# A change to a kernel

A Trainium2 kernel in Tile for eight cores. Each change is traced through the code before it is run; then its result is given, and at the end why.

## The kernel

This version passes the check below. Parts that the changes do not touch are left out, as marked.

~~~python
import concourse.bass as bass
from concourse import mybir
F32 = mybir.dt.float32
BF = mybir.dt.bfloat16
ALU = mybir.AluOpType
ACT = mybir.ActivationFunctionType
AX = mybir.AxisListType
GROUPS = [list(range(8))]
NSA, NSB, NSC = 3.4375, -4.78125, 2.03125
LR0 = -4.600165843963623
KW, EW, DT, SW = 368, 992, 1984, 2240
MESH = ("core_a", "core_b", "hbm")
def dbg(name, ap):
    pass
def input_shard_spec():
    return {
        "L0_attn_x": (MESH, None, None),
        "L0_c": (MESH, None),
        "L0_ffn_w_gate": (MESH, None, None),
        "L0_ffn_w_up": (MESH, None, None),
        "L0_ffn_w_down": (MESH, None, None),
    }
def kernel(tc, ins, outs):
    nc = tc.nc
    V, S, G, T, Y = nc.vector, nc.scalar, nc.gpsimd, nc.tensor, nc.sync
    out = outs[0]
    pid = nc.vector.partition_id()
    from contextlib import ExitStack
    ctx = ExitStack()
    C = ctx.enter_context(tc.sbuf_pool(name="const", bufs=1))
    def ct(shape, dt, name):
        return C.tile(shape, dt, name=name, tag=name)
    xt = ct([128, 4, 256], BF, "xt")
    for b in range(2):
        Y.dma_start(out=xt[64 * b:64 * b + 64], in_=ins["L0_attn_x"][b].rearrange("(i c) d -> c i d", c=64))
    cT = ct([128, 2, 2], BF, "cT")
    for b in range(2):
        S.dma_start(out=cT[:, :, b], in_=ins["L0_c"][b].rearrange("(k p) -> p k", p=128), allow_slow_non_contiguous=True)
    EV = ctx.enter_context(tc.sbuf_pool(name="every", bufs=2))
    wmod = EV.tile([128, 2, 1536], BF, name="wmod", tag="ev", bufs=2)
    S.dma_start(out=wmod[:], in_=ins["L0_wmod"][:, :].rearrange("(k p) m -> p k m", p=128))
    actx = ExitStack()
    W = actx.enter_context(tc.sbuf_pool(name="stage", bufs=1))
    def at(shape, dt, name, bufs=1):
        return W.tile(shape, dt, name=name, tag=name, bufs=bufs)
    wqkv = at([128, 2, 768], BF, "wqkv")
    Y.dma_start(out=wqkv[:], in_=ins["L0_attn_W_qkv"][:, :].rearrange("(k p) m -> p k m", p=128))
    wlr = ct([128, 2, 6], BF, "wlr")
    S.dma_start(out=wlr[:], in_=ins["L0_attn_W_lr"][:, :].rearrange("(k p) m -> p k m", p=128))
    blr = ct([128, 6], BF, "blr")
    S.dma_start(out=blr[:], in_=ins["L0_attn_b_lr"][:].partition_broadcast(128))
    wn = {}
    for w in range(3):
        wn[w] = ct([128, 2, 128], BF, f"w{w}n")
        Y.dma_start(out=wn[w][:], in_=ins[f"L0_attn_w{w}"][:, :, :].rearrange("h p m -> p h m"))
    wp = ct([128, 2, 256], BF, "wp")
    S.dma_start(out=wp[:], in_=ins["L0_attn_W_proj"][:, :].rearrange("(h p) m -> p h m", p=128))
    onw = ct([128, 1], BF, "onw")
    S.dma_start(out=onw[:], in_=ins["L0_attn_onorm_w"][:].unsqueeze(1), allow_slow_non_contiguous=True)
    gwn = ct([64, 256], BF, "gwn")
    S.dma_start(out=gwn[:], in_=ins["L0_ffn_gate_w"][:, :])
    shn = W.tile([128, 2, 3, 256], BF, name="shn")
    for j, src in enumerate(("L0_ffn_sh_gate", "L0_ffn_sh_up")):
        S.dma_start(out=shn[:, j, 0:2], in_=ins[src][0:256, :].rearrange("(r p) d -> p r d", p=128))
        S.dma_start(out=shn[0:96, j, 2], in_=ins[src][256:352, :])
    shdn = W.tile([128, 2, 352], BF, name="shdn")
    S.dma_start(out=shdn[:], in_=ins["L0_ffn_sh_down"][:, :].rearrange("(h p) f -> p h f", p=128))
    idb = ct([128, 128], BF, "idb")
    G.memset(idb[:], 0.0)
    G.affine_select(out=idb[:], in_=idb[:], compare_op=ALU.not_equal, fill=1.0, base=0, pattern=[[-1, 128]], channel_multiplier=1)
    bdo = ct([128, 128], BF, "bdo")
    G.memset(bdo[:], 0.0)
    G.memset(bdo[0:64, 0:64], 1.0)
    G.memset(bdo[64:128, 64:128], 1.0)
    bdof = ct([128, 128], F32, "bdof")
    G.tensor_copy(out=bdof[:], in_=bdo[:])
    mLT = ct([128, 128], BF, "mLT")
    G.memset(mLT[:], 1.0)
    G.affine_select(out=mLT[:], in_=mLT[:], compare_op=ALU.is_gt, fill=0.0, base=0, pattern=[[1, 128]], channel_multiplier=-1)
    mBL = ct([128, 128], BF, "mBL")
    G.memset(mBL[:], 0.0)
    G.memset(mBL[0:64, 64:128], 1.0)
    mLE = ct([128, 128], BF, "mLE")
    G.tensor_tensor(out=mLE[:], in0=bdo[:], in1=mBL[:], op=ALU.add)
    ones = ct([128, 128], BF, "ones")
    G.memset(ones[:], 1.0)
    aI = ct([128, 512], BF, "aI")
    for j in range(4):
        G.tensor_scalar(out=aI[:, j * 128:j * 128 + 128], in0=idb[:], scalar1=NSA, scalar2=None, op0=ALU.mult)
    bI = ct([128, 128], BF, "bI")
    G.tensor_scalar(out=bI[:], in0=idb[:], scalar1=NSB, scalar2=None, op0=ALU.mult)
    half = ct([128, 64], F32, "half")
    G.memset(half[:], 0.5)
    mhalf = ct([128, 64], F32, "mhalf")
    G.memset(mhalf[:], -0.5)
    iota = ct([128, 32], F32, "iota")
    G.iota(out=iota[:], pattern=[[1, 32]], base=0, channel_multiplier=0, allow_small_or_imprecise_dtypes=True)
    mask4 = ct([128, 4], F32, "mask4")
    G.memset(mask4[:], 0.0)
    for j in range(4):
        G.memset(mask4[32 * j:32 * j + 32, j:j + 1], 1.0)
    ltab = ct([128, 8, 8], F32, "ltab")
    G.memset(ltab[:], 0.0)
    for r in range(8):
        if r:
            G.memset(ltab[:, r, 0:r], 1.0)
    modb = ct([128, 6, 256], F32, "modb")
    qkvT, qkn, LL, Kst = {}, {}, {}, {}
    lr = ct([128, 4, 2, 3], F32, "lr")
    x1 = ct([128, 4, 256], F32, "x1")
    h2 = ct([128, 4, 256], BF, "h2")
    h2T = ct([128, 2, 512], BF, "h2T")
    lg = ct([128, 4, 64], F32, "lg")
    sel = ct([128, 4, 64], BF, "sel")
    mx = ct([128, 4, 8], F32, "mx")
    K = actx.enter_context(tc.sbuf_pool(name="work", bufs=1))
    def wt(shape, dt, name, bufs=1):
        return K.tile(shape, dt, name=name, tag=name, bufs=bufs)
    pctx = ExitStack()
    PS = pctx.enter_context(tc.psum_pool(name="psA", bufs=1))
    def pG(name):
        return PS.tile([128, 3, 128], F32, name=name, tag="G", bufs=4)
    def pS(shape, dt, name):
        return PS.tile(shape, dt, name=name, tag="S", bufs=1)
    def pO_(shape, dt, name):
        return PS.tile(shape, dt, name=name, tag="O", bufs=1)
    def pC(shape, dt, name):
        return PS.tile(shape, dt, name=name, tag="C", bufs=2)
    def mm(o, l, r, start=True, stop=True):
        T.matmul(o, l, r, start=start, stop=stop, skip_group_check=True)
    cs = ct([128, 2, 2], F32, "cs")
    S.activation(out=cs[:], in_=cT[:], func=ACT.Sigmoid)
    cf = ct([128, 2, 2], F32, "cf")
    V.tensor_tensor(out=cf[:], in0=cs[:], in1=cT[:], op=ALU.mult)
    chl = [ct([128, 2, 2], BF, "chi"), ct([128, 2, 2], BF, "clo")]
    V.tensor_copy(out=chl[0][:], in_=cf[:])
    V.tensor_tensor(out=chl[1][:], in0=cf[:], in1=chl[0][:], op=ALU.subtract)
    csb = K.tile([128, 2, 2, 128], BF, name="csb", tag="sqq", bufs=1)
    for q in range(2):
        for b in range(2):
            V.tensor_copy(out=csb[:, q, :, 64 * b:64 * b + 64], in_=chl[q][:, :, b:b + 1].to_broadcast([128, 2, 64]))
    for j in range(3):
        pm = pS([128, 512], F32, "pm")
        for q in range(2):
            for k in range(2):
                mm(pm[:], csb[:, q, k, :], wmod[:, k, 512 * j:512 * j + 512], start=(q + k == 0), stop=(q + k == 2))
        S.copy(out=modb[:, 2 * j:2 * j + 2, :].rearrange("p a b -> p (a b)"), in_=pm[:])
    for j in (1, 4):
        V.tensor_scalar(out=modb[:, j], in0=modb[:, j], scalar1=1.0, scalar2=None, op0=ALU.add)
    sgn = K.tile([128, 256], F32, name="sgn", tag="t0", bufs=1)
    for j in (2, 5):
        V.tensor_scalar(out=sgn[:], in0=modb[:, j], scalar1=0.0, scalar2=2.0, op0=ALU.is_ge, op1=ALU.mult)
        V.scalar_tensor_tensor(out=modb[:, j], in0=modb[:, j], scalar=-1.0, in1=modb[:, j], op0=ALU.mult, op1=ALU.max)
        V.tensor_scalar(out=modb[:, j], in0=modb[:, j], scalar1=0.25, scalar2=None, op0=ALU.max)
        V.scalar_tensor_tensor(out=modb[:, j], in0=sgn[:], scalar=-1.0, in1=modb[:, j], op0=ALU.add, op1=ALU.mult)
    def layernorm(src, sh, sc, out_ap, tag, lo=None, E=None):
        st = wt([128, 6], F32, "st", 2)
        V.bn_stats(out=st[:], in_=src)
        mv = wt([128, 2], F32, "mv", 2)
        V.bn_aggr(out=mv[:], in_=st[:])
        ve = wt([128, 1], F32, "ve", 2)
        V.tensor_scalar(out=ve[:], in0=mv[:, 1:2], scalar1=1e-5, scalar2=None, op0=ALU.add)
        rs = wt([128, 1], F32, "rs", 2)
        G.tensor_tensor(out=rs[:], in0=ve[:], in1=mhalf[:, 0:1], op=ALU.pow)
        z = wt([128, 256], F32, "z", 2)
        V.tensor_scalar(out=z[:], in0=src, scalar1=mv[:, 0:1], scalar2=rs[:, 0:1], op0=ALU.subtract, op1=ALU.mult)
        if lo is None:
            V.tensor_tensor(out=z[:], in0=z[:], in1=modb[:, sc], op=ALU.mult)
            V.tensor_tensor(out=out_ap, in0=z[:], in1=modb[:, sh], op=ALU.add)
        else:
            E.tensor_tensor(out=z[:], in0=z[:], in1=modb[:, sc], op=ALU.mult)
            E.tensor_tensor(out=z[:], in0=z[:], in1=modb[:, sh], op=ALU.add)
            S.copy(out=out_ap, in_=z[:])
            E.tensor_tensor(out=lo, in0=z[:], in1=out_ap, op=ALU.subtract)
    R = wt([128, 2, 2, 3, 128], BF, "R", bufs=3)
    pw = pS([128, 2, 128], BF, "pw")
    for h in range(2):
        T.transpose(pw[:, h], wn[1][:, h, :], idb[:])
    for b in range(2):
        G.tensor_copy(out=R[:, :, b, 0], in_=wn[0][:])
        G.tensor_copy(out=R[:, :, b, 1], in_=wn[2][:])
        V.tensor_copy(out=R[:, :, b, 2], in_=pw[:])
    V.tensor_scalar(out=wp[:], in0=wp[:], scalar1=onw[:, 0:1], scalar2=None, op0=ALU.mult)
    wl2 = ct([128, 2, 2, 3], BF, "wl2")
    bl2 = ct([128, 2, 3], F32, "bl2")
    wv = wlr[:].rearrange("p k (i h) -> p k h i", h=2)
    bv = blr[:].rearrange("p (i h) -> p h i", h=2)
    for k in range(2):
        V.tensor_copy(out=wl2[:, k, :, 0:2], in_=wv[:, k, :, 0:3:2])
        V.tensor_copy(out=wl2[:, k, :, 2:3], in_=wv[:, k, :, 1:2])
    V.tensor_scalar(out=bl2[:, :, 0:2], in0=bv[:, :, 0:3:2], scalar1=LR0, scalar2=None, op0=ALU.add)
    V.tensor_scalar(out=bl2[:, :, 2:3], in0=bv[:, :, 1:2], scalar1=LR0, scalar2=None, op0=ALU.add)
    h1T = at([128, 2, 512], BF, "h1T")
    def stageA(ci):
        h1 = wt([128, 256], BF, "h1", 2)
        layernorm(xt[:, ci], 0, 1, h1[:], "l1")
        pt = pS([128, 2, 128], BF, "pt")
        for k in range(2):
            T.transpose(pt[:, k], h1[:, 128 * k:128 * k + 128], idb[:])
        S.copy(out=h1T[:, :, 128 * ci:128 * ci + 128], in_=pt[:])
        pl = pS([128, 6], F32, "pl")
        for k in range(2):
            mm(pl[:], h1T[:, k, 128 * ci:128 * ci + 128], wl2[:, k].rearrange("p h i -> p (h i)"), start=(k == 0), stop=(k == 1))
        V.tensor_tensor(out=lr[:, ci].rearrange("p h i -> p (h i)"), in0=pl[:], in1=bl2[:].rearrange("p h i -> p (h i)"), op=ALU.add)
    Kbuf = [at([128, 2, 3, 128], BF, f"Kst{q}") for q in range(2)]
    for q in range(2):
        G.memset(Kbuf[q][:], 0.0)
    def stageB(ci):
        qkvT[ci] = at([128, 6, 128], BF, "qkvT", 3)
        qkn[ci] = at([128, 6, 128], BF, "qkn", 2)
        LL[ci] = at([128, 2, 3, 128], BF, "LL", 2)
        Kst[ci] = Kbuf[ci % 2]
        pq = [pS([128, 4, 128], F32, "pq0"), pS([128, 2, 128], F32, "pq1")]
        sg = wt([128, 6, 128], F32, "sgq")
        for p, a, b in ((pq[0], 0, 4), (pq[1], 4, 6)):
            for k in range(2):
                mm(p[:].rearrange("p a b -> p (a b)"), h1T[:, k, 128 * ci:128 * ci + 128], wqkv[:, k, 128 * a:128 * b], start=(k == 0), stop=(k == 1))
            S.activation(out=sg[:, a:b], in_=p[:], func=ACT.Sigmoid)
        qk = qkn[ci]
        V.tensor_tensor(out=sg[:, 0:4], in0=pq[0][:], in1=sg[:, 0:4], op=ALU.mult)
        V.tensor_tensor(out=qk[:, 4:6], in0=pq[1][:], in1=sg[:, 4:6], op=ALU.mult)
        sq = wt([128, 4, 128], F32, "sqq")
        G.tensor_tensor(out=sq[:], in0=sg[:, 0:4], in1=sg[:, 0:4], op=ALU.mult)
        n = wt([128, 4], F32, "qn", 2)
        V.reduce_sum(out=n[:], in_=sq[:], axis=AX.X)
        G.tensor_tensor(out=n[:], in0=n[:], in1=half[:, 0:4], op=ALU.pow)
        V.tensor_scalar(out=n[:], in0=n[:], scalar1=1e-5, scalar2=None, op0=ALU.add)
        V.reciprocal(out=n[:], in_=n[:])
        V.tensor_tensor(out=qk[:, 0:4], in0=sg[:, 0:4], in1=n[:].unsqueeze(2).to_broadcast([128, 4, 128]), op=ALU.mult)
        pt = pS([128, 6, 128], BF, "pt6")
        for j in range(6):
            T.transpose(pt[:, j], qk[:, j], idb[:])
        S.copy(out=qkvT[ci][:], in_=pt[:])
        pg = pS([128, 4, 128], F32, "pgs")
        for j in range(4):
            mm(pg[:, j], qkvT[ci][:, 2 + j], qkvT[ci][:, 2 + j])
        for b in range(2):
            sl = slice(64 * b, 64 * b + 64)
            S.copy(out=Kst[ci][sl, :, 0:2, sl], in_=pg[sl, 0:2, sl].unsqueeze(2).to_broadcast([64, 2, 2, 64]))
            S.copy(out=Kst[ci][sl, :, 2, sl], in_=pg[sl, 2:4, sl])
    def stageB2(ci):
        for h in range(2):
            dg = wt([128, 3, 128], BF, "dg")
            G.tensor_tensor(out=dg[:], in0=idb[:].unsqueeze(1).to_broadcast([128, 3, 128]),
                            in1=lr[:, ci, h].unsqueeze(2).to_broadcast([128, 3, 128]), op=ALU.mult)
            pll = pS([128, 3, 128], F32, "pll")
            mm(pll[:].rearrange("p a b -> p (a b)"), bdo[:], dg[:].rearrange("p a b -> p (a b)"))
            for j in range(3):
                S.activation(out=LL[ci][:, h, j], in_=pll[:, j], func=ACT.Copy, scale=lr[:, ci, h, j:j + 1])
    stageA(0)
    stageB(0)
    for ci in range(1, 4):
        stageA(ci)
    lrf = lr[:].rearrange("p a b c -> p (a b c)")
    S.activation(out=lrf, in_=lrf, func=ACT.Softplus)
    stageB2(0)
    def norms(h, Rt, scl):
        sq = wt([128, 2, 3, 128], BF, "sqn", 2)
        V.tensor_tensor(out=sq[:], in0=Rt[:, h], in1=Rt[:, h], op=ALU.mult)
        pn = pC([128, 4], F32, "pn")
        for i in range(2):
            for b in range(2):
                mm(pn[:, 2 * i + b:2 * i + b + 1], sq[:, b, i, :], ones[:, 0:1])
        n6 = wt([128, 6], F32, "nn6", 2)
        V.reduce_sum(out=n6[:, 4:6], in_=sq[:, :, 2], axis=AX.X)
        if scl is None:
            V.tensor_copy(out=n6[:, 0:4], in_=pn[:])
        else:
            V.tensor_tensor(out=n6[:, 0:4], in0=pn[:], in1=scl, op=ALU.mult)
        return n6
    w0n = ct([128, 2, 6], F32, "w0n")
    for h in range(2):
        n6 = norms(h, R, None)
        G.tensor_tensor(out=w0n[:, h], in0=n6[:], in1=half[:, 0:6], op=ALU.pow)
    def flat(ap):
        return ap.rearrange("p a b -> p (a b)")
    def step(ci, R, sig):
        D = {}
# ... lines 279 to 293 left out
        for h in range(2):
# ... lines 295 to 348 left out
            MT = wt([128, 3, 128], BF, f"MT{h}")
# ... lines 350 to 354 left out
        for h in range(2):
# ... lines 356 to 369 left out
            d["dn"] = dn
        def cp(h, dst, src, sc=None):
            if sc is None:
                S.copy(out=dst, in_=src)
            else:
                S.activation(out=dst, in_=src, func=ACT.Copy, scale=sc)
# ... lines 376 to 384 left out
        for h in range(2):
# ... lines 386 to 389 left out
            d["L1"] = K.tile([128, 3, 128], BF, name=f"L1{h}", tag=f"T3{h}", bufs=1)
            cp(h, d["L1"][:], pL[:])
        for h in range(2):
# ... lines 393 to 396 left out
            d["NT"] = K.tile([128, 3, 128], BF, name=f"NT{h}", tag=f"Kd{h}", bufs=1)
            cp(h, d["NT"][:], pNT[:], NSC)
        def vfill(p, h, l):
            mm(flat(p[:, 0:2]), l, flat(st[h]["dn"][:, 0:2]), start=True, stop=False)
            mm(p[:, 2], l, qkn[ci][:, 4 + h], start=False, stop=False)
        def Vv(h, j):
            return st[h]["dn"][:, j] if j < 2 else qkn[ci][:, 4 + h]
        def Uu(h, j):
            return qkn[ci][:, 2 + h] if j < 2 else st[h]["dn"][:, 2]
        for h in range(2):
# ... lines 407 to 411 left out
            d["W1"] = K.tile([128, 3, 128], BF, name=f"W1{h}", tag=f"cM{h}", bufs=1)
            cp(h, d["W1"][:], pW[:], 1.0 / NSC)
        for h in range(2):
# ... lines 415 to 419 left out
            d["TV"] = K.tile([128, 3, 128], BF, name=f"TV{h}", tag=f"MT{h}", bufs=1)
            cp(h, d["TV"][:], pTV[:])
        for h in range(2):
# ... lines 423 to 426 left out
            d["PU"] = K.tile([128, 3, 128], BF, name=f"PU{h}", tag=f"pr{h}", bufs=1)
# ... lines 428 to 466 left out
    def perm_out(ap):
        return ap.rearrange("t (p r i) -> t r p i", p=4, r=8)
    def nat_in(ap):
        return ap.rearrange("t (r p i) -> t r p i", r=8, p=4)
    def opath(ci, R, sig):
        E = V if ci == 3 else G
# ... lines 473 to 483 left out
        S.activation(out=s[:], in_=gh[:, :, 0], func=ACT.Sigmoid)
        V.tensor_tensor(out=sT[:], in0=gh[:, :, 0], in1=gh[:, :, 1], op=ALU.mult)
        V.tensor_tensor(out=sT[:], in0=sT[:], in1=s[:], op=ALU.mult)
# ... lines 487 to 491 left out
        S.copy(out=w1[:], in_=pw[:])
# ... lines 493 to 501 left out
        V.tensor_tensor(out=osq[:], in0=oT[:], in1=oT[:], op=ALU.mult)
# ... lines 503 to 506 left out
        V.tensor_scalar(out=rs[:], in0=pms[:], scalar1=1.0 / 128, scalar2=1e-5, op0=ALU.mult, op1=ALU.add)
        G.tensor_tensor(out=rs[:], in0=rs[:], in1=mhalf[:, 0:2], op=ALU.pow)
# ... lines 509 to 511 left out
        t0 = wt([128, 256], F32, "t0")
        S.activation(out=t0[:], in_=pa[:, 0], func=ACT.Copy, scale=rs[:, 0:1])
        V.scalar_tensor_tensor(out=t0[:], in0=pa[:, 1], scalar=rs[:, 1:2], in1=t0[:], op0=ALU.mult, op1=ALU.add)
# ... lines 515 to 522 left out
        V.tensor_copy(out=h2T[:, :, 128 * ci:128 * ci + 128], in_=pt[:, 0:2])
        loT = wt([128, 2, 128], BF, "loT")
        S.copy(out=loT[:], in_=pt[:, 2:4])
# ... lines 526 to 530 left out
        V.tensor_copy(out=lg[:, ci], in_=pl[:])
        V.max(out=mx[:, ci], in_=lg[:, ci])
        m6 = wt([128, 8], F32, "m6", 2)
        V.tensor_copy(out=m6[:, 0:6], in_=mx[:, ci, 0:6])
        V.tensor_copy(out=m6[:, 6:7], in_=mx[:, ci, 0:1])
        V.tensor_copy(out=m6[:, 7:8], in_=mx[:, ci, 0:1])
        rep = wt([128, 64], F32, "rep")
        V.match_replace(out=rep[:], in_to_replace=m6[:], in_values=lg[:, ci], imm_value=-3.0e38)
        V.tensor_tensor(out=sel[:, ci], in0=rep[:], in1=lg[:, ci], op=ALU.not_equal)
# ... lines 540 to 542 left out
        V.scalar_tensor_tensor(out=posf[:], in0=pp[:], scalar=1.0, in1=sel[:, ci], op0=ALU.add, op1=ALU.mult)
        V.tensor_scalar(out=perm_out(posm[:, ci]), in0=nat_in(posf[:]), scalar1=-1.0, scalar2=None, op0=ALU.add)
# ... lines 545 to 548 left out
    V.tensor_copy(out=gwT[:], in_=pgw[:])
    every = {}
    shT = ct([128, 2, 2, 352], BF, "shT")
    shdT = ct([128, 3, 256], BF, "shdT")
    wl = {}
    def load_pair(p):
# ... lines 555 to 560 left out
        for src, full, tail in (("L0_ffn_w_gate", wgn, wgt), ("L0_ffn_w_up", wun, wut)):
            Y.dma_start(out=full[:], in_=ins[src][es, 0:128, :].rearrange("e f d -> f e d"))
            Y.dma_start(out=tail[:], in_=ins[src][es, 128:176, :].rearrange("e f d -> f e d"))
        for h in range(2):
            Y.dma_start(out=wdn[:, h], in_=ins["L0_ffn_w_down"][es, 128 * h:128 * h + 128, :].rearrange("e p f -> p e f"))
        wl[p] = (wgn, wun, wgt, wut, wdn)
    def prep_pair(p, pp_):
        wgn, wun, wgt, wut, wdn = wl[p]
        stg = C.tile([128, SW], BF, name=f"stg{p}", tag="stg", bufs=4)
        G.memset(stg[:, DT:DT + 256], 0.0)
        for i in range(2):
            for k in range(2):
                G.memset(stg[:, EW * i + KW * k + 304:EW * i + KW * k + 320], 0.0)
        for i in range(2):
            e = i
            ea = stg[:, EW * i:EW * i + EW]
            pe = pp_([128, 960], BF, "pe")
            for k in range(2):
                ks = slice(128 * k, 128 * k + 128)
                b0 = 352 * k
                T.transpose(pe[:, b0:b0 + 128], wgn[:, e, ks], idb[:])
                T.transpose(pe[:, b0 + 128:b0 + 256], wun[:, e, ks], idb[:])
                t0, t1 = (wgt, wut) if i == 0 else (wut, wgt)
                T.transpose(pe[:, b0 + 256:b0 + 304], t0[:, e, ks], idb[0:48, 0:48])
                T.transpose(pe[:, b0 + 304:b0 + 352], t1[:, e, ks], idb[0:48, 0:48])
                T.transpose(pe[:, 704 + 128 * k:832 + 128 * k], wdn[:, k, e, 0:128], idb[:])
            cpy = V.tensor_copy if i == 0 else S.copy
            cpy(out=ea[:, 0:2 * KW].rearrange("p (k f) -> p k f", k=2)[:, :, 0:304], in_=pe[:, 0:704].rearrange("p (k f) -> p k f", k=2)[:, :, 0:304])
            cpy(out=ea[:, 0:2 * KW].rearrange("p (k f) -> p k f", k=2)[:, :, 320:368], in_=pe[:, 0:704].rearrange("p (k f) -> p k f", k=2)[:, :, 304:352])
            cpy(out=ea[:, 2 * KW:EW], in_=pe[:, 704:960])
            pdt = pp_([128, 256], BF, "pdt")
            for k in range(2):
                T.transpose(pdt[64 * i:64 * i + 48, 128 * k:128 * k + 128], wdn[:, k, e, 128:176], idb[:])
            V.tensor_copy(out=stg[64 * i:64 * i + 48, DT:DT + 256], in_=pdt[64 * i:64 * i + 48, :])
        stgs[p] = stg
    stgs = {}
    def bcast(p, pool, tag, bufs):
        every[p] = pool.tile([128, 8, SW], BF, name=f"every{p}", tag=tag, bufs=bufs)
        with tc.collective(replica_groups=GROUPS, shared_outs=[every[p][:]], sems=1) as cc:
            (recv,) = cc.sems
            inc = cc.remote_dma_broadcast_einops(every[p][:], stgs[p][:], remote_sem=recv, repeat="R p f -> S p R f")
            cc.wait_inc(recv, inc, acquire=[every[p][:]])
    def prep_shared():
        for j in range(2):
            pe = pO_([128, 704], BF, "psh")
            for k in range(2):
                for r in range(3):
                    n = 128 if r < 2 else 96
                    T.transpose(pe[:, 352 * k + 128 * r:352 * k + 128 * r + n], shn[0:n, j, r, 128 * k:128 * k + 128], idb[0:n, 0:n])
            V.tensor_copy(out=shT[:, j].rearrange("p a b -> p (a b)"), in_=pe[:])
        pe = pO_([128, 3, 256], BF, "pshd")
        for r in range(3):
            n = 128 if r < 2 else 96
            for k in range(2):
                T.transpose(pe[0:n, r, 128 * k:128 * k + 128], shdn[:, k, 128 * r:128 * r + n], idb[:])
        V.tensor_copy(out=shdT[:, 0:2], in_=pe[:, 0:2])
        V.tensor_copy(out=shdT[0:96, 2], in_=pe[0:96, 2])
    load_pair(0)
    load_pair(1)
    prep_pair(0, pO_)
    load_pair(2)
    bcast(0, EV, "ev", 2)
    states = []
    sig = None
    for ci in range(4):
        if ci < 3:
            with tc.high_priority(19800):
                stageB(ci + 1)
                stageB2(ci + 1)
        if ci > 0:
            with tc.high_priority(19920):
                opath(ci - 1, *states[ci - 1])
        with tc.high_priority(20000):
            R, sig = step(ci, R, sig)
        states.append((R, sig))
        if ci == 0:
            prep_pair(1, pO_)
            load_pair(3)
            prep_shared()
            bcast(1, EV, "ev", 2)
        if ci == 2:
            prep_pair(2, pS)
            prep_pair(3, pS)
    opath(3, *states[3])
    dbg("x1", x1[:])
    gp = pS([128, 4, 64], F32, "gp")
    for ci in range(4):
        for cj in range(4):
            mm(gp[:, ci], (mLT if cj == ci else mLE if cj < ci else mBL)[:], sel[:, cj], start=(cj == 0), stop=(cj == 3))
    pc = pO_([128, 64], F32, "pc")
    for ci in range(4):
        mm(pc[:], ones[:], sel[:, ci], start=(ci == 0), stop=(ci == 3))
    cnt = ct([128, 64], F32, "cnt")
    V.tensor_copy(out=cnt[:], in_=pc[:])
    gpos = K.tile([128, 4, 64], F32, name="gpos", tag="z", bufs=2)
    V.tensor_copy(out=gpos[:], in_=gp[:])
    call = ct([128, 8, 64], F32, "call")
    with tc.collective(replica_groups=GROUPS, shared_outs=[call[:]], sems=1) as cc:
        (recv,) = cc.sems
        inc = cc.remote_dma_broadcast_einops(call[:], cnt[:], remote_sem=recv, repeat="R p f -> S p R f")
        cc.wait_inc(recv, inc, acquire=[call[:]])
    nmx = ct([128, 4], F32, "nmx")
    V.tensor_scalar(out=nmx[:], in0=mx[:, :, 0], scalar1=-1.0, scalar2=None, op0=ALU.mult)
    Z = ct([128, 4], F32, "Z")
    ex = K.tile([128, 4, 64], F32, name="ex", tag="z", bufs=2)
    for ci in range(4):
        S.activation(out=ex[:, ci], in_=lg[:, ci], func=ACT.Exp, bias=nmx[:, ci:ci + 1], accum_out=Z[:, ci:ci + 1])
    V.tensor_tensor(out=ex[:], in0=ex[:], in1=sel[:], op=ALU.mult)
    sm = ct([128, 4], F32, "sm")
    V.reduce_sum(out=sm[:], in_=ex[:], axis=AX.X)
    V.scalar_tensor_tensor(out=sm[:], in0=Z[:], scalar=1e-20, in1=sm[:], op0=ALU.mult, op1=ALU.add)
    V.reciprocal(out=sm[:], in_=sm[:])
    t8 = K.tile([128, 8, 64], F32, name="t8", tag="sqq", bufs=1)
    lrow = ct([128, 8], F32, "lrow")
    V.tensor_copy(out=lrow[:], in_=ltab[:].rearrange("p a b -> p (a b)")[:, bass.ds(pid * 8, 8)])
    V.tensor_tensor(out=t8[:], in0=call[:], in1=lrow[:].unsqueeze(2).to_broadcast([128, 8, 64]), op=ALU.mult)
    base = ct([128, 64], F32, "base")
    V.reduce_sum(out=base[:], in_=t8[:].rearrange("p r e -> p e r"), axis=AX.X)
    V.tensor_tensor(out=gpos[:], in0=gpos[:], in1=base[:].unsqueeze(1).to_broadcast([128, 4, 64]), op=ALU.add)
    V.scalar_tensor_tensor(out=ex[:], in0=gpos[:], scalar=768.0, in1=ex[:], op0=ALU.is_lt, op1=ALU.mult)
    for ci in range(4):
        V.tensor_scalar(out=perm_out(wq[:, ci]), in0=nat_in(ex[:, ci]), scalar1=sm[:, ci:ci + 1], scalar2=None, op0=ALU.mult)
# ... lines 683 to 686 left out
    MP = ctx.enter_context(tc.sbuf_pool(name="moe", bufs=1, reuse_waits="tile"))
    def mt(shape, dt, name):
        return MP.tile(shape, dt, name=name, tag=name)
    def mw(shape, dt, name, bufs=2):
        return MP.tile(shape, dt, name=name, tag=name, bufs=bufs)
    bcast(2, MP, "ev2", 1)
    PM = ctx.enter_context(tc.psum_pool(name="psM", bufs=1, reuse_waits="tile"))
    y0 = PM.tile([128, 2, 256], F32, name="y0", tag="y0", bufs=1)
    y1 = PM.tile([128, 2, 256], F32, name="y1", tag="y1", bufs=1)
    yy = [y0, y1]
    def pB(shape, dt, name):
        return PM.tile(shape, dt, name=name, tag="B", bufs=6)
    hsT = mt([128, 3, 512], BF, "hsT")
    for r in range(3):
        n = 128 if r < 2 else 96
        pgm = pB([128, 512], F32, "pgm")
        pum = pB([128, 512], F32, "pum")
        for j, p in ((0, pgm), (1, pum)):
            for k in range(2):
                mm(p[0:n], shT[:, j, k, 128 * r:128 * r + n], h2T[:, k, :], start=(k == 0), stop=(k == 1))
        sl = mw([128, 512], BF, "shs")
        S.activation(out=sl[0:n], in_=pgm[0:n], func=ACT.Silu)
        V.tensor_tensor(out=hsT[0:n, r], in0=pum[0:n], in1=sl[0:n], op=ALU.mult)
    for ci in range(4):
        for r in range(3):
            n = 128 if r < 2 else 96
            mm(yy[ci // 2][:, ci % 2], hsT[0:n, r, 128 * ci:128 * ci + 128], shdT[0:n, r, :],
               start=(ci % 2 == 0 and r == 0), stop=False)
    hTt = [mt([128, 4, 128], BF, f"hTt{q}") for q in range(2)]
    for q in range(2):
        G.memset(hTt[q][:], 0.0)
    st = {}
    def moeA(gp_):
        Sg = mw([128, 4, 8, 32], BF, "Sg", 2)
        V.tensor_tensor(out=Sg[:], in0=posm[:, :, 8 * gp_:8 * gp_ + 8].unsqueeze(3).to_broadcast([128, 4, 8, 32]),
                        in1=iota[:].unsqueeze(1).unsqueeze(1).to_broadcast([128, 4, 8, 32]), op=ALU.is_equal)
        xg = mw([128, 2, 4, 256], BF, "xg", 2)
        for hf in range(2):
            for c2 in range(2):
                px = pB([128, 2, 256], F32, "px")
                for q in range(2):
                    ci = 2 * c2 + q
                    mm(px[:, q], h2[:, ci, 128 * hf:128 * hf + 128], Sg[:, ci].rearrange("t e s -> t (e s)"))
                (S.copy if hf == 0 else V.tensor_copy)(out=xg[:, hf, 2 * c2:2 * c2 + 2], in_=px[:])
        for g in (2 * gp_, 2 * gp_ + 1):
            st[g] = dict(xg=xg, Sg=Sg, o=128 * (g % 2))
    def moeT(g):
        d = st[g]
        o = 4 * (g % 2)
        Sw = mw([128, 4, 4, 32], BF, "Sw", 2)
        G.tensor_tensor(out=Sw[:], in0=d["Sg"][:, :, o:o + 4, :], in1=wq[:, :, 4 * g:4 * g + 4].unsqueeze(3).to_broadcast([128, 4, 4, 32]), op=ALU.mult)
        ST = mw([128, 4, 128], BF, "ST", 2)
        ps = pB([128, 4, 128], BF, "pst")
        for ci in range(4):
            T.transpose(ps[:, ci], Sw[:, ci].rearrange("t e s -> t (e s)"), idb[:])
        V.tensor_copy(out=ST[:], in_=ps[:])
        d["ST"] = ST
    def wcols(g, j):
        Rk, i = 2 * (g % 4) + j // 2, j % 2
        return every[g // 4][:, Rk, EW * i:EW * i + EW]
    def moeB(g):
        d = st[g]
        xv = d["xg"][:, :, :, d["o"]:d["o"] + 128].rearrange("p k c (e s) -> p k c e s", e=4)
        pg0 = pB([128, 4, 128], F32, "pg0")
        pu0 = pB([128, 4, 128], F32, "pu0")
        ptl = pB([128, 4, 128], F32, "ptl")
        for o, c0, m in ((pg0, 0, 128), (pu0, 128, 128), (ptl, 256, 112)):
            for j in range(4):
                for k in range(2):
                    mm(o[0:m, j].rearrange("p (c s) -> p c s", c=4), wcols(g, j)[:, KW * k + c0:KW * k + c0 + m], xv[:, k, :, j, :], start=(k == 0), stop=(k == 1))
        sg0 = mw([128, 4, 128], BF, "sg0")
        S.activation(out=sg0[:], in_=pg0[:], func=ACT.Silu)
        hT0 = mw([128, 4, 128], BF, "hT0")
        V.tensor_tensor(out=hT0[:], in0=pu0[:], in1=sg0[:], op=ALU.mult)
        sgt = mw([128, 4, 128], BF, "sgt")
        ht = hTt[g % 2]
        for i in range(2):
            a, b = (0, 64) if i == 0 else (64, 0)
            js = slice(i, 4, 2)
            S.activation(out=sgt[a:a + 48, js], in_=ptl[a:a + 48, js], func=ACT.Silu)
            V.tensor_tensor(out=ht[a:a + 48, js], in0=ptl[b:b + 48, js], in1=sgt[a:a + 48, js], op=ALU.mult)
        d["hT0"], d["ht"] = hT0, ht
    def moeC(g):
        d = st[g]
        Og = mw([128, 4, 256], BF, "Og", 2)
        for c2 in range(2):
            pO = pB([128, 2, 256], F32, "pO")
            for cc_ in range(2):
                ci = 2 * c2 + cc_
                for kk in range(2):
                    for j in range(4):
                        o = pO[32 * j:32 * j + 32, cc_]
                        if kk == 0:
                            mm(o, d["hT0"][:, j, 32 * ci:32 * ci + 32], wcols(g, j)[:, 2 * KW:EW], start=True, stop=False)
                        else:
                            mm(o, d["ht"][:, j, 32 * ci:32 * ci + 32], every[g // 4][:, 2 * (g % 4) + j // 2, DT:DT + 256], start=False, stop=True)
            (S.copy if c2 == 0 else V.tensor_copy)(out=Og[:, 2 * c2:2 * c2 + 2], in_=pO[:])
        for ci in range(4):
            mm(yy[ci // 2][:, ci % 2], d["ST"][:, ci, :], Og[:, ci, :], start=False, stop=(g == 15))
    moeA(0)
    for g in range(16):
        if g == 5:
            bcast(3, EV, "ev", 2)
        if g % 2 == 1 and g < 15:
            moeA((g + 1) // 2)
        moeB(g)
        moeT(g)
        if g > 0:
            moeC(g - 1)
    moeC(15)
    fin = mt([128, 4, 256], BF, "fin")
    tmp = mt([128, 4, 256], F32, "tmp")
    ov = out[:, :, :].rearrange("(r b) (i c) d -> b i c r d", b=2, c=64)
    fall2 = EV.tile([128, 2, 8, 512], BF, name="fall", tag="ev", bufs=2)
    for c2 in range(2):
        V.tensor_tensor(out=tmp[:, 2 * c2:2 * c2 + 2], in0=yy[c2][:], in1=modb[:, 5].unsqueeze(1).to_broadcast([128, 2, 256]), op=ALU.mult)
        V.tensor_tensor(out=fin[:, 2 * c2:2 * c2 + 2], in0=tmp[:, 2 * c2:2 * c2 + 2], in1=x1[:, 2 * c2:2 * c2 + 2], op=ALU.add)
        fall = fall2[:, c2]
        with tc.collective(replica_groups=GROUPS, shared_outs=[fall], sems=1) as cc:
            (recv,) = cc.sems
            inc = cc.remote_dma_broadcast_einops(fall, fin[:, 2 * c2:2 * c2 + 2].rearrange("p a b -> p (a b)"), remote_sem=recv, repeat="R p f -> S p R f")
            cc.wait_inc(recv, inc, acquire=[fall])
        for i in range(2):
            for b in range(2):
                e = Y if b == 0 else S
                e.dma_start(out=ov[b, 2 * c2 + i], in_=fall[64 * b:64 * b + 64, :, 256 * i:256 * i + 256])
    ctx.close()
~~~

## The check

Each version is built for the chip and then run in the instruction-level simulator with its race detector on. The run must end, and the outputs must be finite and agree with the reference within bounds. A version can fail by a data race, a semaphore race, a deadlock, NaN or inf, wrong values, a read of memory that it has not written, or a refusal by the build. The simulator fills memory that was never written with NaN and refuses most reads of bytes that still belong to an earlier tile. Tile gives a tile its slot at its first write; tiles of one tag take their slots in the order in which the code first writes them, while other ready work may be reordered; a deadlock over slots is found when the kernel is built.

## Change 1, to the kernel above

~~~diff
--- before.py
+++ after.py
@@ -31,78 +31,77 @@
     def ct(shape, dt, name):
         return C.tile(shape, dt, name=name, tag=name)
     xt = ct([128, 4, 256], BF, "xt")
-    for b in range(2):
-        Y.dma_start(out=xt[64 * b:64 * b + 64], in_=ins["L0_attn_x"][b].rearrange("(i c) d -> c i d", c=64))
     cT = ct([128, 2, 2], BF, "cT")
-    for b in range(2):
-        S.dma_start(out=cT[:, :, b], in_=ins["L0_c"][b].rearrange("(k p) -> p k", p=128), allow_slow_non_contiguous=True)
     EV = ctx.enter_context(tc.sbuf_pool(name="every", bufs=2))
     wmod = EV.tile([128, 2, 1536], BF, name="wmod", tag="ev", bufs=2)
-    S.dma_start(out=wmod[:], in_=ins["L0_wmod"][:, :].rearrange("(k p) m -> p k m", p=128))
     actx = ExitStack()
     W = actx.enter_context(tc.sbuf_pool(name="stage", bufs=1))
     def at(shape, dt, name, bufs=1):
         return W.tile(shape, dt, name=name, tag=name, bufs=bufs)
     wqkv = at([128, 2, 768], BF, "wqkv")
+    wlr = ct([128, 2, 6], BF, "wlr")
+    blr = ct([128, 6], BF, "blr")
+    wn = {w: ct([128, 2, 128], BF, f"w{w}n") for w in range(3)}
+    wp = ct([128, 2, 256], BF, "wp")
+    onw = ct([128, 1], BF, "onw")
+    gwn = ct([64, 256], BF, "gwn")
+    shn = W.tile([128, 2, 3, 256], BF, name="shn")
+    shdn = W.tile([128, 2, 352], BF, name="shdn")
+    wmv = ins["L0_wmod"][:, :].rearrange("(k p) m -> p k m", p=128)
+    S.dma_start(out=cT[:, :, 0], in_=ins["L0_c"][0].rearrange("(k p) -> p k", p=128), allow_slow_non_contiguous=True)
+    S.dma_start(out=wmod[:, :, 0:512], in_=wmv[:, :, 0:512])
+    S.dma_start(out=wmod[:, :, 512:1536], in_=wmv[:, :, 512:1536])
+    Y.dma_start(out=xt[0:64], in_=ins["L0_attn_x"][0].rearrange("(i c) d -> c i d", c=64))
+    Y.dma_start(out=cT[:, :, 1], in_=ins["L0_c"][1].rearrange("(k p) -> p k", p=128), allow_slow_non_contiguous=True)
+    Y.dma_start(out=xt[64:128], in_=ins["L0_attn_x"][1].rearrange("(i c) d -> c i d", c=64))
     Y.dma_start(out=wqkv[:], in_=ins["L0_attn_W_qkv"][:, :].rearrange("(k p) m -> p k m", p=128))
-    wlr = ct([128, 2, 6], BF, "wlr")
-    S.dma_start(out=wlr[:], in_=ins["L0_attn_W_lr"][:, :].rearrange("(k p) m -> p k m", p=128))
-    blr = ct([128, 6], BF, "blr")
-    S.dma_start(out=blr[:], in_=ins["L0_attn_b_lr"][:].partition_broadcast(128))
-    wn = {}
-    for w in range(3):
-        wn[w] = ct([128, 2, 128], BF, f"w{w}n")
+    Y.dma_start(out=wlr[:], in_=ins["L0_attn_W_lr"][:, :].rearrange("(k p) m -> p k m", p=128))
+    Y.dma_start(out=blr[:], in_=ins["L0_attn_b_lr"][:].partition_broadcast(128))
+    for w in (0, 2, 1):
         Y.dma_start(out=wn[w][:], in_=ins[f"L0_attn_w{w}"][:, :, :].rearrange("h p m -> p h m"))
-    wp = ct([128, 2, 256], BF, "wp")
-    S.dma_start(out=wp[:], in_=ins["L0_attn_W_proj"][:, :].rearrange("(h p) m -> p h m", p=128))
-    onw = ct([128, 1], BF, "onw")
-    S.dma_start(out=onw[:], in_=ins["L0_attn_onorm_w"][:].unsqueeze(1), allow_slow_non_contiguous=True)
-    gwn = ct([64, 256], BF, "gwn")
-    S.dma_start(out=gwn[:], in_=ins["L0_ffn_gate_w"][:, :])
-    shn = W.tile([128, 2, 3, 256], BF, name="shn")
-    for j, src in enumerate(("L0_ffn_sh_gate", "L0_ffn_sh_up")):
-        S.dma_start(out=shn[:, j, 0:2], in_=ins[src][0:256, :].rearrange("(r p) d -> p r d", p=128))
-        S.dma_start(out=shn[0:96, j, 2], in_=ins[src][256:352, :])
-    shdn = W.tile([128, 2, 352], BF, name="shdn")
-    S.dma_start(out=shdn[:], in_=ins["L0_ffn_sh_down"][:, :].rearrange("(h p) f -> p h f", p=128))
+    def late_loads():
+        Y.dma_start(out=wp[:], in_=ins["L0_attn_W_proj"][:, :].rearrange("(h p) m -> p h m", p=128))
+        Y.dma_start(out=onw[:], in_=ins["L0_attn_onorm_w"][:].unsqueeze(1), allow_slow_non_contiguous=True)
+        Y.dma_start(out=gwn[:], in_=ins["L0_ffn_gate_w"][:, :])
+        for j, src in enumerate(("L0_ffn_sh_gate", "L0_ffn_sh_up")):
+            Y.dma_start(out=shn[:, j, 0:2], in_=ins[src][0:256, :].rearrange("(r p) d -> p r d", p=128))
+            Y.dma_start(out=shn[0:96, j, 2], in_=ins[src][256:352, :])
+        Y.dma_start(out=shdn[:], in_=ins["L0_ffn_sh_down"][:, :].rearrange("(h p) f -> p h f", p=128))
+    mhalf = ct([128, 64], F32, "mhalf")
+    G.memset(mhalf[:], -0.5)
+    half = ct([128, 64], F32, "half")
+    G.memset(half[:], 0.5)
     idb = ct([128, 128], BF, "idb")
     G.memset(idb[:], 0.0)
     G.affine_select(out=idb[:], in_=idb[:], compare_op=ALU.not_equal, fill=1.0, base=0, pattern=[[-1, 128]], channel_multiplier=1)
-    bdo = ct([128, 128], BF, "bdo")
-    G.memset(bdo[:], 0.0)
-    G.memset(bdo[0:64, 0:64], 1.0)
-    G.memset(bdo[64:128, 64:128], 1.0)
-    bdof = ct([128, 128], F32, "bdof")
-    G.tensor_copy(out=bdof[:], in_=bdo[:])
-    mLT = ct([128, 128], BF, "mLT")
-    G.memset(mLT[:], 1.0)
-    G.affine_select(out=mLT[:], in_=mLT[:], compare_op=ALU.is_gt, fill=0.0, base=0, pattern=[[1, 128]], channel_multiplier=-1)
-    mBL = ct([128, 128], BF, "mBL")
-    G.memset(mBL[:], 0.0)
-    G.memset(mBL[0:64, 64:128], 1.0)
-    mLE = ct([128, 128], BF, "mLE")
-    G.tensor_tensor(out=mLE[:], in0=bdo[:], in1=mBL[:], op=ALU.add)
     ones = ct([128, 128], BF, "ones")
     G.memset(ones[:], 1.0)
-    aI = ct([128, 512], BF, "aI")
-    for j in range(4):
-        G.tensor_scalar(out=aI[:, j * 128:j * 128 + 128], in0=idb[:], scalar1=NSA, scalar2=None, op0=ALU.mult)
+    bdo = ct([128, 128], BF, "bdo")
+    bdof = ct([128, 128], F32, "bdof")
+    mLT = ct([128, 128], BF, "mLT")
+    mBL = ct([128, 128], BF, "mBL")
+    mLE = ct([128, 128], BF, "mLE")
+    aI = ct([128, 384], BF, "aI")
     bI = ct([128, 128], BF, "bI")
-    G.tensor_scalar(out=bI[:], in0=idb[:], scalar1=NSB, scalar2=None, op0=ALU.mult)
-    half = ct([128, 64], F32, "half")
-    G.memset(half[:], 0.5)
-    mhalf = ct([128, 64], F32, "mhalf")
-    G.memset(mhalf[:], -0.5)
     iota = ct([128, 32], F32, "iota")
-    G.iota(out=iota[:], pattern=[[1, 32]], base=0, channel_multiplier=0, allow_small_or_imprecise_dtypes=True)
-    mask4 = ct([128, 4], F32, "mask4")
-    G.memset(mask4[:], 0.0)
-    for j in range(4):
-        G.memset(mask4[32 * j:32 * j + 32, j:j + 1], 1.0)
     ltab = ct([128, 8, 8], F32, "ltab")
-    G.memset(ltab[:], 0.0)
-    for r in range(8):
-        if r:
+    def consts2():
+        G.memset(bdo[:], 0.0)
+        G.memset(bdo[0:64, 0:64], 1.0)
+        G.memset(bdo[64:128, 64:128], 1.0)
+        G.tensor_copy(out=bdof[:], in_=bdo[:])
+        for j in range(3):
+            V.tensor_scalar(out=aI[:, j * 128:j * 128 + 128], in0=idb[:], scalar1=NSA, scalar2=None, op0=ALU.mult)
+        V.tensor_scalar(out=bI[:], in0=idb[:], scalar1=NSB, scalar2=None, op0=ALU.mult)
+    def consts3():
+        G.memset(mLT[:], 1.0)
+        G.affine_select(out=mLT[:], in_=mLT[:], compare_op=ALU.is_gt, fill=0.0, base=0, pattern=[[1, 128]], channel_multiplier=-1)
+        G.memset(mBL[:], 0.0)
+        G.memset(mBL[0:64, 64:128], 1.0)
+        G.tensor_tensor(out=mLE[:], in0=bdo[:], in1=mBL[:], op=ALU.add)
+        G.iota(out=iota[:], pattern=[[1, 32]], base=0, channel_multiplier=0, allow_small_or_imprecise_dtypes=True)
+        G.memset(ltab[:], 0.0)
+        for r in range(1, 8):
             G.memset(ltab[:, r, 0:r], 1.0)
     modb = ct([128, 6, 256], F32, "modb")
     qkvT, qkn, LL, Kst = {}, {}, {}, {}
@@ -135,24 +134,27 @@
     chl = [ct([128, 2, 2], BF, "chi"), ct([128, 2, 2], BF, "clo")]
     V.tensor_copy(out=chl[0][:], in_=cf[:])
     V.tensor_tensor(out=chl[1][:], in0=cf[:], in1=chl[0][:], op=ALU.subtract)
-    csb = K.tile([128, 2, 2, 128], BF, name="csb", tag="sqq", bufs=1)
+    csb = K.tile([128, 2, 2, 128], BF, name="csb", tag="csb", bufs=1)
     for q in range(2):
         for b in range(2):
             V.tensor_copy(out=csb[:, q, :, 64 * b:64 * b + 64], in_=chl[q][:, :, b:b + 1].to_broadcast([128, 2, 64]))
-    for j in range(3):
+    def modmm(j):
         pm = pS([128, 512], F32, "pm")
         for q in range(2):
             for k in range(2):
                 mm(pm[:], csb[:, q, k, :], wmod[:, k, 512 * j:512 * j + 512], start=(q + k == 0), stop=(q + k == 2))
         S.copy(out=modb[:, 2 * j:2 * j + 2, :].rearrange("p a b -> p (a b)"), in_=pm[:])
-    for j in (1, 4):
+    modmm(0)
+    for j in (1,):
         V.tensor_scalar(out=modb[:, j], in0=modb[:, j], scalar1=1.0, scalar2=None, op0=ALU.add)
-    sgn = K.tile([128, 256], F32, name="sgn", tag="t0", bufs=1)
-    for j in (2, 5):
-        V.tensor_scalar(out=sgn[:], in0=modb[:, j], scalar1=0.0, scalar2=2.0, op0=ALU.is_ge, op1=ALU.mult)
-        V.scalar_tensor_tensor(out=modb[:, j], in0=modb[:, j], scalar=-1.0, in1=modb[:, j], op0=ALU.mult, op1=ALU.max)
-        V.tensor_scalar(out=modb[:, j], in0=modb[:, j], scalar1=0.25, scalar2=None, op0=ALU.max)
-        V.scalar_tensor_tensor(out=modb[:, j], in0=sgn[:], scalar=-1.0, in1=modb[:, j], op0=ALU.add, op1=ALU.mult)
+    def modclamp():
+        V.tensor_scalar(out=modb[:, 4], in0=modb[:, 4], scalar1=1.0, scalar2=None, op0=ALU.add)
+        sgn = K.tile([128, 256], F32, name="sgn", tag="t0", bufs=1)
+        for j in (2, 5):
+            V.tensor_scalar(out=sgn[:], in0=modb[:, j], scalar1=0.0, scalar2=2.0, op0=ALU.is_ge, op1=ALU.mult)
+            V.scalar_tensor_tensor(out=modb[:, j], in0=modb[:, j], scalar=-1.0, in1=modb[:, j], op0=ALU.mult, op1=ALU.max)
+            V.tensor_scalar(out=modb[:, j], in0=modb[:, j], scalar1=0.25, scalar2=None, op0=ALU.max)
+            V.scalar_tensor_tensor(out=modb[:, j], in0=sgn[:], scalar=-1.0, in1=modb[:, j], op0=ALU.add, op1=ALU.mult)
     def layernorm(src, sh, sc, out_ap, tag, lo=None, E=None):
         st = wt([128, 6], F32, "st", 2)
         V.bn_stats(out=st[:], in_=src)
@@ -177,10 +179,9 @@
     for h in range(2):
         T.transpose(pw[:, h], wn[1][:, h, :], idb[:])
     for b in range(2):
-        G.tensor_copy(out=R[:, :, b, 0], in_=wn[0][:])
-        G.tensor_copy(out=R[:, :, b, 1], in_=wn[2][:])
+        S.copy(out=R[:, :, b, 0], in_=wn[0][:])
+        S.copy(out=R[:, :, b, 1], in_=wn[2][:])
         V.tensor_copy(out=R[:, :, b, 2], in_=pw[:])
-    V.tensor_scalar(out=wp[:], in0=wp[:], scalar1=onw[:, 0:1], scalar2=None, op0=ALU.mult)
     wl2 = ct([128, 2, 2, 3], BF, "wl2")
     bl2 = ct([128, 2, 3], F32, "bl2")
     wv = wlr[:].rearrange("p k (i h) -> p k h i", h=2)
@@ -204,7 +205,7 @@
         V.tensor_tensor(out=lr[:, ci].rearrange("p h i -> p (h i)"), in0=pl[:], in1=bl2[:].rearrange("p h i -> p (h i)"), op=ALU.add)
     Kbuf = [at([128, 2, 3, 128], BF, f"Kst{q}") for q in range(2)]
     for q in range(2):
-        G.memset(Kbuf[q][:], 0.0)
+        V.memset(Kbuf[q][:], 0.0)
     def stageB(ci):
         qkvT[ci] = at([128, 6, 128], BF, "qkvT", 3)
         qkn[ci] = at([128, 6, 128], BF, "qkn", 2)
@@ -247,13 +248,22 @@
             mm(pll[:].rearrange("p a b -> p (a b)"), bdo[:], dg[:].rearrange("p a b -> p (a b)"))
             for j in range(3):
                 S.activation(out=LL[ci][:, h, j], in_=pll[:, j], func=ACT.Copy, scale=lr[:, ci, h, j:j + 1])
-    stageA(0)
-    stageB(0)
-    for ci in range(1, 4):
-        stageA(ci)
-    lrf = lr[:].rearrange("p a b c -> p (a b c)")
-    S.activation(out=lrf, in_=lrf, func=ACT.Softplus)
-    stageB2(0)
+    with tc.high_priority(30000):
+        stageA(0)
+        stageB(0)
+    consts2()
+    with tc.high_priority(25000):
+        for ci in range(1, 4):
+            stageA(ci)
+        lrf = lr[:].rearrange("p a b c -> p (a b c)")
+        S.activation(out=lrf, in_=lrf, func=ACT.Softplus)
+        stageB2(0)
+    late_loads()
+    modmm(1)
+    modmm(2)
+    modclamp()
+    V.tensor_scalar(out=wp[:], in0=wp[:], scalar1=onw[:, 0:1], scalar2=None, op0=ALU.mult)
+    consts3()
     def norms(h, Rt, scl):
         sq = wt([128, 2, 3, 128], BF, "sqn", 2)
         V.tensor_tensor(out=sq[:], in0=Rt[:, h], in1=Rt[:, h], op=ALU.mult)
@@ -584,14 +594,14 @@
                 T.transpose(pe[:, b0 + 256:b0 + 304], t0[:, e, ks], idb[0:48, 0:48])
                 T.transpose(pe[:, b0 + 304:b0 + 352], t1[:, e, ks], idb[0:48, 0:48])
                 T.transpose(pe[:, 704 + 128 * k:832 + 128 * k], wdn[:, k, e, 0:128], idb[:])
-            cpy = V.tensor_copy if i == 0 else S.copy
+            cpy = S.copy
             cpy(out=ea[:, 0:2 * KW].rearrange("p (k f) -> p k f", k=2)[:, :, 0:304], in_=pe[:, 0:704].rearrange("p (k f) -> p k f", k=2)[:, :, 0:304])
             cpy(out=ea[:, 0:2 * KW].rearrange("p (k f) -> p k f", k=2)[:, :, 320:368], in_=pe[:, 0:704].rearrange("p (k f) -> p k f", k=2)[:, :, 304:352])
             cpy(out=ea[:, 2 * KW:EW], in_=pe[:, 704:960])
             pdt = pp_([128, 256], BF, "pdt")
             for k in range(2):
                 T.transpose(pdt[64 * i:64 * i + 48, 128 * k:128 * k + 128], wdn[:, k, e, 128:176], idb[:])
-            V.tensor_copy(out=stg[64 * i:64 * i + 48, DT:DT + 256], in_=pdt[64 * i:64 * i + 48, :])
+            S.copy(out=stg[64 * i:64 * i + 48, DT:DT + 256], in_=pdt[64 * i:64 * i + 48, :])
         stgs[p] = stg
     stgs = {}
     def bcast(p, pool, tag, bufs):
@@ -623,6 +633,9 @@
     states = []
     sig = None
     for ci in range(4):
+        if ci == 1:
+            with tc.high_priority(19800):
+                prep_pair(2, pS)
         if ci < 3:
             with tc.high_priority(19800):
                 stageB(ci + 1)
@@ -639,7 +652,6 @@
             prep_shared()
             bcast(1, EV, "ev", 2)
         if ci == 2:
-            prep_pair(2, pS)
             prep_pair(3, pS)
     opath(3, *states[3])
     dbg("x1", x1[:])
@@ -696,28 +708,29 @@
     yy = [y0, y1]
     def pB(shape, dt, name):
         return PM.tile(shape, dt, name=name, tag="B", bufs=6)
-    hsT = mt([128, 3, 512], BF, "hsT")
-    for r in range(3):
-        n = 128 if r < 2 else 96
-        pgm = pB([128, 512], F32, "pgm")
-        pum = pB([128, 512], F32, "pum")
-        for j, p in ((0, pgm), (1, pum)):
-            for k in range(2):
-                mm(p[0:n], shT[:, j, k, 128 * r:128 * r + n], h2T[:, k, :], start=(k == 0), stop=(k == 1))
-        sl = mw([128, 512], BF, "shs")
-        S.activation(out=sl[0:n], in_=pgm[0:n], func=ACT.Silu)
-        V.tensor_tensor(out=hsT[0:n, r], in0=pum[0:n], in1=sl[0:n], op=ALU.mult)
-    for ci in range(4):
-        for r in range(3):
-            n = 128 if r < 2 else 96
-            mm(yy[ci // 2][:, ci % 2], hsT[0:n, r, 128 * ci:128 * ci + 128], shdT[0:n, r, :],
-               start=(ci % 2 == 0 and r == 0), stop=False)
     hTt = [mt([128, 4, 128], BF, f"hTt{q}") for q in range(2)]
     for q in range(2):
         G.memset(hTt[q][:], 0.0)
     st = {}
+    def shared_expert():
+        hsT = mt([128, 3, 512], BF, "hsT")
+        for r in range(3):
+            n = 128 if r < 2 else 96
+            pgm = pB([128, 512], F32, "pgm")
+            pum = pB([128, 512], F32, "pum")
+            for j, p in ((0, pgm), (1, pum)):
+                for k in range(2):
+                    mm(p[0:n], shT[:, j, k, 128 * r:128 * r + n], h2T[:, k, :], start=(k == 0), stop=(k == 1))
+            sl = mw([128, 512], BF, "shs")
+            S.activation(out=sl[0:n], in_=pgm[0:n], func=ACT.Silu)
+            V.tensor_tensor(out=hsT[0:n, r], in0=pum[0:n], in1=sl[0:n], op=ALU.mult)
+        for ci in range(4):
+            for r in range(3):
+                n = 128 if r < 2 else 96
+                mm(yy[ci // 2][:, ci % 2], hsT[0:n, r, 128 * ci:128 * ci + 128], shdT[0:n, r, :],
+                   start=(ci % 2 == 0 and r == 0), stop=False)
     def moeA(gp_):
-        Sg = mw([128, 4, 8, 32], BF, "Sg", 2)
+        Sg = C.tile([128, 4, 8, 32], BF, name="Sg", tag="Sg", bufs=2)
         V.tensor_tensor(out=Sg[:], in0=posm[:, :, 8 * gp_:8 * gp_ + 8].unsqueeze(3).to_broadcast([128, 4, 8, 32]),
                         in1=iota[:].unsqueeze(1).unsqueeze(1).to_broadcast([128, 4, 8, 32]), op=ALU.is_equal)
         xg = mw([128, 2, 4, 256], BF, "xg", 2)
@@ -783,13 +796,16 @@
             (S.copy if c2 == 0 else V.tensor_copy)(out=Og[:, 2 * c2:2 * c2 + 2], in_=pO[:])
         for ci in range(4):
             mm(yy[ci // 2][:, ci % 2], d["ST"][:, ci, :], Og[:, ci, :], start=False, stop=(g == 15))
-    moeA(0)
+    with tc.high_priority(400):
+        moeA(0)
     for g in range(16):
         if g == 5:
             bcast(3, EV, "ev", 2)
         if g % 2 == 1 and g < 15:
             moeA((g + 1) // 2)
         moeB(g)
+        if g == 0:
+            shared_expert()
         moeT(g)
         if g > 0:
             moeC(g - 1)
~~~

### Trace

1. The hunks, in order.
- Loads: tiles are declared first. `cT` is split between the S and Y queues, `wmod` becomes two DMAs (columns 0:512 and 512:1536), and `wp`, `onw`, `gwn`, `shn`, `shdn` move into `late_loads()` on Y.
- Constants: split into an early part, `consts2` and `consts3`. `aI` shrinks from 512 to 384 columns and `mask4` disappears.
- Modulation: `csb` gets its own tag. `modmm(0)` runs early; `modmm(1)`, `modmm(2)` and `modclamp` run late.
- `R` copies go from G to S, the `wp` scaling moves later, and the `Kbuf` memset goes from G to V.
- `stageA(0)`/`stageB(0)` run at priority 30000; the other `stageA` calls, the softplus and `stageB2(0)` run at 25000.
- `prep_pair` copies all go to S. `prep_pair(2, pS)` moves to the head of ci == 1.
- The shared expert becomes a function called after `moeB(0)`. `Sg` moves to pool C. `moeA(0)` gets priority 400.

2. Loads. Does every byte still arrive? `cT[:, :, 0]` and `cT[:, :, 1]` are both written before `S.activation(out=cs[:], in_=cT[:]...)`. The two halves of `xt` cover partitions 0:64 and 64:128. `wmod` columns 0:512 plus 512:1536 make 1536. `wn` is loaded for w = 0, 2, 1, so all three of its tiles are filled. Each DMA completes under its own semaphore, which Tile emits from tile dependencies, so queue order carries no data here. All are plain loads without a cast or transpose, legal from SP and ACT. Closed.

3. `late_loads()`. Is anything read before it? `wp` and `onw` are read by `V.tensor_scalar(out=wp[:], ...)`, traced after `late_loads()`. `shn` and `shdn` are read in `prep_shared`, at ci == 0 of the main loop. The `gwT` block that ends in `V.tensor_copy(out=gwT[:], in_=pgw[:])` is further down; the lines feeding it are left out, but they follow `opath`'s definition and so follow the call. Before the call, the stages read `wqkv`, `wl2` and `bl2`, whose sources are loaded early.

4. Constants. `stageA` needs `mhalf` and `idb`, and `stageB` needs `half` and `idb`; all are written in the early part. `norms` needs `ones`, also early. `stageB2(0)` multiplies by `bdo[:]`, and `consts2()` is traced just before it; its lower priority is harmless because the dependency remains. In `consts3`, `mLE` reads `bdo` and `mBL`, both written by then. After `consts3`, `mLT` is first used in `opath`, `mLE` and `mBL` for `gp`, `iota` in `moeA`, `ltab` in `lrow`. The `ltab` loop over r = 1..7 equals the old loop with `if r`. These close by trace order.

5. `aI` and `mask4`. Is column 384:512 or `mask4` read? No printed line reads either. The printed tiles in `step` are [128, 3, 128], which is 384 columns, so the new width matches a full-width operand. The lines that use `aI` are left out, so this closes only as far as the print goes. `aI` and `bI` on V use an immediate scalar and bf16 SBUF operands, which is legal.

6. Modulation. `modmm(0)` writes `modb[:, 0:2]`, and `stageA` uses `sh` = 0 and `sc` = 1, with index 1 raised by 1.0 before the stage. Indices 2..5 come from `modmm(1)` and `modmm(2)`. `modclamp` then adjusts 4, 2 and 5, all before `opath` is called. Nothing is read unwritten.

7. Would the `csb` lifetime cause a slot cycle? Under tag `sqq` with one buffer, `stageB(0)`'s `sq` would need the slot while `modmm(2)`, later in the code, still reads `csb`. The new `tag="csb"` removes that. `sgn` in `t0` is first written before `opath`'s `t0`, and it is released by `modclamp`'s last line.

8. Tag S, one PSUM slot. The first writes run pm(0), pw, then `pt` and `pl` of stageA(0), `stageB(0)`'s tiles, `stageA(1..3)`, `pll`, pm(1), pm(2). Each tile's readers are an S or V copy traced immediately after it and need no later S tile. `stageB` allocates pq0 and pq1, but pq0's last reader, `V.tensor_tensor(out=sg[:, 0:4], in0=pq[0][:]...)`, is traced after pq1's matmul. Is that a cycle? The reader needs only pq0 and `sg[:, 0:4]`, both ready before pq1, and lies on V while pq1 is written on T, so it can be scheduled first. The high priorities permute ready work only.

9. `wmod` in tag `ev`, two slots. `wmod` takes one, `every[0]` the other, and `every[1]` waits for `modmm(2)`'s last read. `modmm(2)` is traced before both broadcasts and depends on neither. No cycle.

10. `prep_pair`. For i = 0 and 1, S copies the same ranges: 0:304, 320:368, 736:992 and the DT rows 0:48 or 64:112. The gaps stay covered by the two memsets. ScalarE reads bf16 from PSUM at aligned addresses, which the Trainium skill's PSUM page allows. At ci == 1, `prep_pair(2, pS)` needs `wl[2]`, loaded before the loop. `load_pair`'s buffers are left out, but earlier consumption only releases them earlier. Its `pe` takes 1920 bytes, within one bank, and `stg` has four buffers for four pairs. Tag S sees it before `stageB(2)` without a dependency back.

11. Shared expert. Is the start flag still first in `y0`/`y1`? At g = 0 the order is `moeB(0)`, `shared_expert()`, `moeT(0)`; `moeC(0)` first runs at g = 1. The matmul at r = 0 with ci = 0 or 2 therefore precedes every routed write to its bank, and the write dependency on the same tile keeps it there. For ci = 1 and 3, the first write finds cleared bits and overwrites, as the Trainium skill's PSUM page describes. The final stop stays at g = 15.

12. Tag B, six slots. The order is four px, then pg0, pu0, ptl, then three pgm/pum pairs. Every holder is drained by its own copy or multiply, none waiting on a later B tile. `hTt` is zeroed before `moeB(0)`.

13. `Sg` in pool C has two slots. At g = 3, `moeA(2)` needs slot 0, whose readers end at `moeT(0)` and `moeT(1)`, both traced earlier. Trip g = 13 with `moeA(7)` reuses the slot of `moeA(5)`, done at `moeT(11)`. `Sg` takes 2 × 2048 bytes, now permanently; `csb` adds 1024 and `aI` gives back 256. The total cannot be formed from the print, so space remains the open question.

14. Weighing. No certain fault was met. The riskiest new access is the late write of `modb`, `wp` and the shared-expert sum, closed by trace order before `opath` and by `if g == 0: shared_expert()` ahead of `moeC(0)`. What remains is SBUF room and the unseen uses of `aI` and `mask4`. The forecast is that the version passes.

Verdict before the run: it passes the check (chance of passing: 80 in 100).

### Result

The version passed the check.

## Why change 1 passed

A near version deadlocked:

~~~text
concourse.bass_interp.DeadlockException: Deadlock detected!
Tile h1_318 (needed by I-330, InstTensorTensor from kernel.py::171) is waiting for a slot of tag 'h1' (without tag= or offset=, a tile's tag is its name) of pool 'work' (bufs=2); all of that tag's slots are held by h1_276, h1_297.
Tile sqq_243 (needed by I-244, InstTensorTensor from kernel.py::224) is waiting for a slot of tag 'sqq' (without tag= or offset=, a tile's tag is its name) of pool 'work' (bufs=1); all of that tag's slots are held by csb_173.
[cut]
~~~

From that version to this one:

~~~diff
--- before.py
+++ after.py
@@ -135,5 +135,5 @@
     V.tensor_copy(out=chl[0][:], in_=cf[:])
     V.tensor_tensor(out=chl[1][:], in0=cf[:], in1=chl[0][:], op=ALU.subtract)
-    csb = K.tile([128, 2, 2, 128], BF, name="csb", tag="sqq", bufs=1)
+    csb = K.tile([128, 2, 2, 128], BF, name="csb", tag="csb", bufs=1)
     for q in range(2):
         for b in range(2):
~~~

The easiest place to break was `csb`. Change 1 moves `modmm(1)` and `modmm(2)` behind `stageB(0)`, and both still read `csb[:, q, k, :]`. In the near version `csb` carries `tag="sqq", bufs=1`, the tag whose only slot `sq = wt([128, 4, 128], F32, "sqq")` needs in `stageB(0)`.

The message names that wait: `sqq_243` waits while `csb_173` holds the slot.

The release could not come early. Each `modmm` needs a `pm` tile of tag `S`, which has one slot. Tiles of one tag are first written in code order, as the check states, so `pm` of `modmm(1)` comes after `pt6` and `pgs` of `stageB(0)`. `pt6` needs `qk`, whose norm comes from `sq`. That closes the cycle; this middle part comes from the code, since the message is cut. The `h1_318` wait is likely a consequence: `h1_276` and `h1_297` need transposes into tag `S` behind `pt6`.

`tag="csb"` gives `csb` its own slot, so `sq` waits for no later `modmm`. In the kernel before change 1 sharing was safe because `for j in range(3)` ran all three products before `stageB(0)`. The build finds such a deadlock, so nothing of it reaches a chip.

The trace in hindsight. Step 7 decided it: `csb` and `sq` in one slot, with `modmm(2)` later in the code. It left out the link through tag `S` that stops `modmm` from running early.

Step 12, "drained by its own copy or multiply": `pg0` and `pgm` are drained by `S.activation(..., func=ACT.Silu)`, and `ptl` by that and a multiply. Step 8, "an S or V copy": `pl` is read by an add, `pq0` and `pq1` by Sigmoid and a multiply. Neither alters the conclusion.

Step 2 gave no ground for "without a cast", as the input dtypes are not printed; the ground is that the kernel before change 1 loads the same inputs into the same tiles from the same two queues and passes. Its "Each DMA completes under its own semaphore" is false: Tile has eight semaphores for the DMAs of these queues, and the early loads alone are twelve DMAs. The conclusion needs only that each reader waits for its own loads, which Tile's tracked dependencies give. Steps 4, 5 and 10 rested on left-out lines. The result settles the doubts over space, `aI` and `mask4` for this check. Step 14 named other accesses as riskiest.

To carry over. When a reader of a single-slot tile is moved later, check whether a tile of the same tag is first written in between, and whether the moved reader must itself queue behind that tile through another tag, here the PSUM tag `S`.
